# A change to a kernel

A Trainium2 kernel in raw Bass. Each change is traced through the code before it is run; then its result is given, and at the end why.

## The inputs

The reference program's inputs, by name, type and shape:

~~~text
x: float32 [3125, 64]
src: int32 [100000]
dst: int32 [100000]
edge_attr_32: float32 [100000, 32]
L0_gnn_u: float32 [64, 32]
L0_gnn_W1: float32 [160, 32]
L0_gnn_b1: float32 [32]
L0_gnn_W2: float32 [32, 32]
L0_gnn_b2: float32 [32]
L0_gnn_W3: float32 [32, 32]
L0_gnn_b3: float32 [32]
L0_gnn_W4: float32 [160, 32]
L0_gnn_b4: float32 [32]
L0_gnn_W5: float32 [32, 32]
L0_gnn_b5: float32 [32]
L0_gnn_W6: float32 [32, 64]
L0_gnn_b6: float32 [64]
L1_gnn_Wq0: float32 [64, 64]
L1_gnn_bq0: float32 [64]
L1_gnn_Wk0: float32 [64, 64]
L1_gnn_bk0: float32 [64]
L1_gnn_Wv0: float32 [64, 64]
L1_gnn_bv0: float32 [64]
L1_gnn_Ws0: float32 [64, 64]
L1_gnn_bs0: float32 [64]
L1_gnn_ln0_g: float32 [64]
L1_gnn_ln0_b: float32 [64]
L1_gnn_Wq: float32 [3, 64, 64]
L1_gnn_bq: float32 [3, 64]
L1_gnn_Wk: float32 [3, 64, 64]
L1_gnn_bk: float32 [3, 64]
L1_gnn_Wv: float32 [3, 64, 64]
L1_gnn_bv: float32 [3, 64]
L1_gnn_Ws: float32 [3, 64, 64]
L1_gnn_bs: float32 [3, 64]
L1_gnn_ln_g: float32 [3, 64]
L1_gnn_ln_b: float32 [3, 64]
L2_gnn_W1: float32 [4, 4]
L2_gnn_W2: float32 [16, 16]
L2_gnn_epsilons: float32 [4]
L2_gnn_mlp1_w: float32 [16, 128]
L2_gnn_mlp1_b: float32 [16]
L2_gnn_mlp2_w: float32 [6, 16]
L2_gnn_mlp2_b: float32 [6]
L3_gnn_attn_w: float32 [128, 1]
L3_gnn_lin_w: float32 [64, 128]
L3_gnn_lin_b: float32 [64]
~~~

## The kernel

This version passes the check below. Parts that the changes do not touch are left out, as marked.

~~~python
from contextlib import ExitStack, contextmanager
import numpy as np
import concourse.bass as bass
from concourse import mybir
from concourse.alu_op_type import AluOpType as ALU
F32 = mybir.dt.float32
I32 = mybir.dt.int32
U32 = mybir.dt.uint32
BF16 = mybir.dt.bfloat16
ACT = mybir.ActivationFunctionType
AX = mybir.AxisListType
ds = bass.ds
P = 128
N = 3125
F = 64
M = 32
NC = -(-N // P)
NP = NC * P
FULL = N // P
REST = N - FULL * P
E = 100000
BLK = 512
NB = 50
# ... lines 24 to 28 left out
PAD_NODE = N
# ... lines 30 to 36 left out
assert ND * DB >= N and EP >= E and ND * DB <= NP
class Steps:
    def __init__(self, eng, sem, base=0):
        self.eng, self.sem, self.base, self.n = eng, sem, base, 0
    def mark(self, ins):
        ins.then_inc(self.sem, 1)
        self.n += 1
    def do(self, ins):
        self.mark(ins)
        self.eng.wait_ge(self.sem, self.base + self.n)
class Phase:
# ... lines 48 to 50 left out
    def sb(self, name, shape, dt=F32):
        return self.ctx.enter_context(self.nc.sbuf_tensor(f"{self.name}_{name}", shape, dt))
    def ps(self, name, shape, dt=F32):
        return self.ctx.enter_context(self.nc.psum_tensor(f"{self.name}_{name}", shape, dt))
    def sem(self, name):
        self.sems.append(self.nc.alloc_semaphore(f"{self.name}_{name}"))
        return self.sems[-1]
# ... lines 58 to 62 left out
        ph = Phase(nc, ctx, name)
# ... lines 64 to 66 left out
def chunked(dram, lo=0, hi=NP):
    return dram[lo:hi, :].rearrange("(c p) f -> p c f", p=P)
# ... lines 69 to 82 left out
def setup_phase(nc, io, dram, keep):
    with phase(nc, "su") as ph:
# ... lines 85 to 100 left out
        away, has = ph.sb("away", [P, NC]), ph.sb("has", [P, NC])
        pp = ph.ps("pp", [P, 4, 512])
        cleared, loaded, consts, projected = (ph.sem(n) for n in ("cleared", "loaded", "consts", "projected"))
        last_in, zeroed, got_rows, idx_ready, copied = (ph.sem(n) for n in ("last_in", "zeroed", "got_rows", "idx_ready", "copied"))
        stored, dv, po, first_ready, spread = (ph.sem(n) for n in ("stored", "dv", "po", "first_ready", "spread"))
        spread_zero = ph.sem("spread_zero")
        block = ph.block()
        @block.sync
        def _(sp):
# ... lines 110 to 116 left out
            sp.dma_start(xT[:, 0:N], io["xT"]).then_inc(loaded, 16)
            sp.dma_start(keep["x"][:, 0:FULL, :], chunked(io["x"], 0, FULL * P)).then_inc(loaded, 16)
            sp.dma_start(keep["x"][0:REST, FULL, :], io["x"][FULL * P:N, :]).then_inc(loaded, 16)
# ... lines 120 to 125 left out
        def _(act):
# ... lines 127 to 131 left out
            for k in range(COUNTS // P // 4000):
                act.dma_start(counts[:, 4000 * k:4000 * (k + 1)], zeros[:, :]).then_inc(zeroed, 16)
            act.dma_start(dram["counts"][COUNTS:COUNTS + 4 * P, :].rearrange("(p q) o -> p (q o)", p=P), zeros[:, 0:4]).then_inc(zeroed, 16)
            act.wait_ge(zeroed, 16 * (COUNTS // P // 4000 + 1))
        @block.gpsimd
        def _(pool):
# ... lines 138 to 143 left out
            s.mark(pool.affine_select(out=keep["ident"][:, :], in_=keep["ident"][:, :], compare_op=ALU.not_equal,
                                      fill=1.0, base=0, pattern=[[-1, P]], channel_multiplier=1))
            tri = keep["earlier"][:, 3 * P:4 * P]
            s.mark(pool.affine_select(out=tri, in_=tri, compare_op=ALU.is_gt,
                                      fill=1.0, base=0, pattern=[[-1, P]], channel_multiplier=1))
            s.mark(pool.iota(nid_i[:, :], [[P, NC]], 0, 1))
            s.mark(pool.iota(dump_i[:, :], [[P, 4]], COUNTS, 1))
# ... lines 151 to 168 left out
        def _(dve):
# ... lines 170 to 175 left out
            s.mark(dve.tensor_copy(tile_last[:, :], tile_last_i[:, :]))
            s.mark(dve.tensor_copy(keep["dump"][:, :], dump_i[:, :]))
# ... lines 178 to 185 left out
            s.mark(dve.scalar_tensor_tensor(keep["key"][:, :], keep["dst"][:, :], float(NP), keep["src"][:, :],
# ... lines 187 to 195 left out
            for k, op in enumerate((ALU.is_lt, ALU.is_le)):
                s.mark(dve.tensor_tensor(below[:, k, :, :], rows[:, k, :, :],
                                         keep["nid"][:, :].rearrange("p (c o) -> p c o", o=1).to_broadcast([P, NC, P]), op))
            dve.wait_ge(dv, s.n)
            for k in range(2):
                s.mark(dve.tensor_reduce(in_row[:, k, :], below[:, k, :, :], AX.X, ALU.add))
            dve.wait_ge(dv, s.n)
            for k, out in enumerate((keep["first"], keep["last"])):
                s.mark(dve.scalar_tensor_tensor(out[:, :], bound_tile[:, k, :], float(P), in_row[:, k, :],
                                                ALU.mult, ALU.add))
            dve.wait_ge(dv, s.n)
            s.mark(dve.tensor_tensor(keep["degree"][:, :], keep["last"][:, :], keep["first"][:, :], ALU.subtract))
            s.do(dve.tensor_scalar(keep["last"][:, :], keep["last"][:, :], -1.0, None, ALU.add))
            s.mark(dve.tensor_scalar(keep["last_idx"][:, :], keep["last"][:, :], 0.0, None, ALU.max))
            s.mark(dve.tensor_scalar(away[:, :], keep["nid"][:, :], float(EP), None, ALU.add))
            s.do(dve.tensor_scalar(has[:, :], keep["degree"][:, :], 0.0, None, ALU.is_gt))
            s.do(dve.tensor_tensor(bound_tile[:, 0, :], keep["first"][:, :], away[:, :], ALU.subtract))
            s.do(dve.tensor_tensor(bound_tile[:, 0, :], bound_tile[:, 0, :], has[:, :], ALU.mult))
            dve.tensor_tensor(keep["first_idx"][:, :], bound_tile[:, 0, :], away[:, :], ALU.add).then_inc(first_ready, 1)
def message_phase(nc, io, dram, keep):
    with phase(nc, "ms") as ph:
# ... lines 217 to 230 left out
        same = ph.sb("same", [P, 4, 4 * P], BF16)
# ... lines 232 to 244 left out
        wz, weights, staged, keyed, keyfree, placed = (ph.sem(n) for n in ("wz", "weights", "staged", "keyed", "keyfree", "placed"))
        multiplied, mm1, mm2, mm3, act1, act2, act3 = (ph.sem(n) for n in ("multiplied", "mm1", "mm2", "mm3", "act1", "act2", "act3"))
        scanned, turned, masked, turned_out, out_st = (ph.sem(n) for n in ("scanned", "turned", "masked", "turned_out", "out_st"))
        counted, dv, ds0, rows_turned, spread = (ph.sem(n) for n in ("counted", "dv", "ds0", "rows_turned", "spread"))
        rows_in = [ph.sem(f"rows_in{u}") for u in range(2)]
        attr_in = [ph.sem(f"attr_in{u}") for u in range(2)]
        seq_in = [ph.sem(f"seq_in{u}") for u in range(2)]
        got = [[ph.sem(f"got{u}_{i}") for i in range(ST)] for u in range(2)]
# ... lines 253 to 257 left out
        def loop(eng, body, count=NB // 2):
            with eng.Fori(0, count - 1) as it:
                body(it, False)
            body(count - 1, True)
        @block.sync
        def _(sp):
            sp.wait_ge(wz, 1)
            k = 0
            for q in range(4):
                lo = M * q
                for w, b, ww, bb in ((w1, b1, io["L0_gnn_W1"][2 * F:2 * F + M, :], "L0_gnn_b1"),
                                     (w2, b2, io["L0_gnn_W2"], "L0_gnn_b2"), (w3, b3, io["L0_gnn_W3"], "L0_gnn_b3")):
                    sp.dma_start(w[lo:lo + M, lo:lo + M], ww).then_inc(weights, 16)
                    sp.dma_start(b[lo:lo + M, :], column(io[bb])).then_inc(weights, 16)
                    k += 2
            assert k == 24
            def load(b, at, u):
                for q in range(4):
                    sp.dma_start(first_rows[u][:, :, q, :], spread_d[q, b]).then_inc(rows_in[u], 16)
                sp.dma_start(attr[u][:, :], attr_d[:, ds(at, BLK)]).then_inc(attr_in[u], 16)
                for q in range(4):
                    sp.dma_start(seq[u][M * q:M * q + M, :],
                                 seq_d[q:q + 1, ds(at, BLK + 1)].to_broadcast([M, BLK + 1])).then_inc(seq_in[u], 16)
            load(0, 0, 0)
            load(1, BLK, 1)
            at, done = sp.alloc_register("edges_loaded"), sp.alloc_register("blocks_done")
            sp.reg_mov(at, BLK)
            sp.reg_mov(done, 0)
            with sp.Fori(0, NB // 2 - 1):
                for u in range(2):
                    sp.reg_add(at, at, BLK)
                    sp.reg_add(done, done, 1)
                    blocks = sp.snap(done)
# ... lines 291 to 294 left out
                    load(blocks + 1, sp.snap(at), u)
            sp.wait_ge(weights, 16 * 24)
        @block.gpsimd
        def _(pool):
            turn = pool.alloc_register("block_turn")
            sent = pool.alloc_register("tiles_counted")
            pool.reg_mov(turn, 0)
            pool.reg_mov(sent, 0)
            def body(it, last):
                for u in range(2):
                    pool.reg_add(turn, turn, 1)
                    now = pool.snap(turn)
                    pool.wait_ge(ds0, 1)
                    pool.wait_ge(placed, now)
                    pool.wait_ge(mm1, now)
                    for i in range(ST):
                        for q in range(4):
                            j = 4 * i + q
                            pool.indirect_dma_start(
                                dram["counts"], bass.IndirectOffsetOnAxis(place[u][:, j:j + 1].bitcast(U32), 0),
                                mult[u][:, j:j + 1], None, compute_op=ALU.add).then_inc(counted, 16)
                        for q in range(4):
                            pool.indirect_dma_start(
                                got_s[u][:, i, q, :], None, dram["table_src"],
                                bass.IndirectOffsetOnAxis(st_src[u][:, i, q:q + 1].bitcast(U32), 0)).then_inc(got[u][i], 16)
                        pool.reg_add(sent, sent, 64)
                        so_far = pool.snap(sent)
                        pool.wait_ge(ds0, 1)
                        pool.wait_ge(counted, so_far)
            with pool.Fori(0, NB // 2) as it:
                body(it, False)
        @block.vector
        def _(dve):
# ... lines 328 to 339 left out
            def places(b, u, s):
                dve.wait_ge(staged, b + 1)
                for i in range(ST):
# ... lines 343 to 349 left out
                    dve.sem_inc(keyfree, 1)
                keys, spare = st_key[u][:, :, :], keep["dump"][:, :].rearrange("p (o q) -> p o q", o=1).to_broadcast([P, ST, 4])
                far = moved[:, :].rearrange("p (i q) -> p i q", q=4)
                s.mark(dve.tensor_scalar(lead[:, :], mult[u][:, :], OFTEN, None, ALU.is_lt))
# ... lines 354 to 356 left out
            def along(b, u, s, it):
# ... lines 358 to 360 left out
                dve.sem_inc(masked, 1)
# ... lines 362 to 378 left out
            def body(it, last):
                for u in range(2):
                    b = it * 2 + u
                    if not (last and u == 1):
                        s = Steps(dve, dv, (b + 1) * PER)
                        stage(b + 1, 1 - u)
                        places(b + 1, 1 - u, s)
                        along(b + 1, 1 - u, s, it + u)
                        assert s.n == PER
                    scans(b, u)
                    dve.wait_ge(counted, (b + 1) * 16 * 4 * ST)
            loop(dve, body)
        @block.tensor
        def _(pe):
            pe.sem_inc(mm1, 2)
# ... lines 394 to 408 left out
            pe.sem_inc(keyfree, 2)
            keys(0, 0)
            turn_rows(0, 0, 0)
            def body(it, last):
                for u in range(2):
                    b = it * 2 + u
                    if not (last and u == 1):
                        keys(b + 1, 1 - u)
                        pe.wait_ge(spread, b + 1)
                        turn_rows(b + 1, 1 - u, it + u)
                    pe.wait_ge(attr_in[u], it * 16 + 16)
                    pe.matmul(p1[:, :], w1[:, :], attr[u][:, :], start=True, stop=False).then_inc(multiplied, 1)
                    pe.wait_ge(spread, b + 1)
                    pe.matmul(p1[:, :], keep["ident"][:, :], of_dst[u][:, :], start=False, stop=False)
                    for i in range(ST):
                        pe.wait_ge(got[u][i], it * 64 + 64)
                        ins = pe.matmul(p1[:, P * i:P * i + P], got_s[u][:, i, :, :].rearrange("p q m -> p (q m)"),
                                        keep["ident"][:, :], start=False, stop=(i == ST - 1))
                    ins.then_inc(mm1, 1)
                    pe.wait_ge(act1, b + 1)
                    pe.matmul(p2[:, :], w2[:, :], h1[:, :], start=True, stop=True).then_inc(mm2, 1)
                    pe.wait_ge(act2, b + 1)
                    pe.matmul(p3[:, :], w3[:, :], h2[:, :], start=True, stop=True).then_inc(mm3, 1)
                    pe.wait_ge(scanned, b + 1)
                    for of, to in ((run_sum, pts), (run_max, ptm)):
                        for i in range(ST):
                            ins = pe.transpose(to[:, P * i:P * i + P], of[u][:, P * i:P * i + P], keep["ident"][:, :])
                    ins.then_inc(turned, 1)
            loop(pe, body)
        @block.scalar
        def _(act):
            act.wait_ge(weights, 16 * 24)
            def body(it, last):
                for u in range(2):
                    b = it * 2 + u
                    act.wait_ge(mm1, b + 3)
                    act.activation(h1[:, :], p1[:, :], ACT.Relu, bias=b1[:, 0:1]).then_inc(act1, 1)
                    act.wait_ge(mm2, b + 1)
                    act.activation(h2[:, :], p2[:, :], ACT.Relu, bias=b2[:, 0:1]).then_inc(act2, 1)
                    act.wait_ge(mm3, b + 1)
                    act.activation(h3[:, :], p3[:, :], ACT.Identity, bias=b3[:, 0:1]).then_inc(act3, 1)
                    act.wait_ge(turned, b + 1)
                    for of, lo in ((pts, 0), (ptm, M)):
                        ins = act.activation(out_t[:, :, :, lo:lo + M],
                                             of[:, :].rearrange("p (i q m) -> p i q m", i=ST, q=4), ACT.Copy)
                    ins.then_inc(turned_out, 1)
                    act.wait_ge(turned_out, b + 1)
                    for q in range(4):
                        act.dma_start(quarter[q, b], out_t[:, :, q, :]).then_inc(out_st, 16)
                    act.wait_ge(out_st, b * 64 + 64)
            with act.Fori(0, NB // 2) as it:
                body(it, False)
def spread(col, f=F):
    return col.rearrange("p (c o) -> p c o", o=1).to_broadcast([P, NC, f])
def norm_scratch(ph):
    w = {k: ph.sb(f"ln_{k}", [P, NC]) for k in ("mean", "var", "dev", "rstd")}
    w["mid"], w["square"] = (ph.sb(f"ln_{k}", [P, NC, F]) for k in ("mid", "square"))
    w["has_var"], w["has_dev"] = ph.sem("ln_has_var"), ph.sem("ln_has_dev")
    return w
def norm_vector(dve, s, w, k, x, out):
# ... lines 469 to 476 left out
    s.mark(dve.tensor_tensor(out, w["mid"][:, :, :], spread(w["rstd"][:, :]), ALU.mult))
# ... lines 478 to 480 left out
def node_phase(nc, io, dram, keep):
    with phase(nc, "nd") as ph:
# ... lines 483 to 487 left out
        has, inv = ph.sb("has", [P, NC]), ph.sb("inv", [P, NC])
# ... lines 489 to 499 left out
        loaded, got, joined, turned, copied, mm, acted, dv, rows_in = (ph.sem(n) for n in (
# ... lines 501 to 522 left out
        def _(dve):
            s = Steps(dve, dv)
            s.mark(dve.memset(a5[M:M + 1, :], 1.0))
# ... lines 526 to 531 left out
            s.do(dve.tensor_scalar(has[:, :], keep["degree"][:, :], 0.0, None, ALU.is_gt))
            s.do(dve.tensor_tensor(inv[:, :], inv[:, :], has[:, :], ALU.mult))
            s.mark(dve.tensor_copy(cat[:, :, 0:F], keep["x"][:, :, :]))
# ... lines 535 to 544 left out
            dve.tensor_tensor(cat[:, :, F + M:P], runs[:, :, M:2 * M], spread(has[:, :], M), ALU.mult).then_inc(joined, 1)
# ... lines 546 to 585 left out
NS = -(-N // SW)
NG = -(-NC // 4)
BLOCKS = [(SW * b, min(SW, N - SW * b)) for b in range(NS)]
GROUPS = [[(k, min(P, N - P * k)) for k in range(4 * g, min(4 * g + 4, NC))] for g in range(NG)]
HALVES = [(0, 3 * SW), (3 * SW, N)]
AUG = F + 1
class Softmax:
    def __init__(self, nc, ph, dram, l, ring, ahead, counts=False):
        self.l, self.ring, self.ahead, self.counts = l, ring, ahead, counts
        self.buffers = 4 if counts else 2
        self.unroll = max(ring, self.buffers)
        self.counts_d = dram["counts"][0:COUNTS, :].rearrange("(c p s) o -> c p (s o)", p=P, s=NP)[:, :, 0:N]
        self.logs_d = dram["logs"].rearrange("(c p) s -> c p s", p=P)
        self.logs = [ph.sb(f"logs{k}", [P, N]) for k in range(self.buffers)]
        self.xs = [ph.sb(f"xs{u}", [P, N]) for u in range(ring)]
        self.esT = ph.sb("esT", [P, NC, P])
        self.v = ph.sb("v", [P, NC, AUG])
        self.sums = ph.sb("sums", [P, NC * AUG])
        self.den = ph.sb("den", [P, NC])
        self.peaks = ph.sb("peaks", [P, NS])
        self.neg = [ph.sb(f"neg{u}", [P, 1]) for u in range(2)]
        self.pa = ph.ps("pa", [P, 8, SW])
        self.flat = self.pa[:, :, :].rearrange("p b n -> p (b n)")
# ... lines 609 to 614 stand in the diff
            ph.sem(n) for n in ("ready", "peaked", "negated", "exped", "turned_es", "even", "odd", "weighed", "summed"))
    def loop(self, eng, body):
        turns = (NC - self.ahead) // self.unroll
        with eng.Fori(0, turns) as it:
            for i in range(self.unroll):
                body(it * self.unroll + i, i)
        for c in range(turns * self.unroll, NC):
            body(c, c % self.unroll)
    def has(self, c):
        return type(c) is not int or c < NC
    def load(self, sp):
        of, n = (self.counts_d if self.counts else self.logs_d), self.buffers
        for k in range(n):
            sp.dma_start(self.logs[k][:, :], of[k]).then_inc(self.logs_in[k], 16)
        used, done, stores = (sp.alloc_register(f"{name}{self.l}") for name in ("logs_used", "chunks_done", "logs_stored"))
        sp.reg_mov(used, 0)
        sp.reg_mov(done, 0)
        sp.reg_mov(stores, 0)
        def again(k, more=True):
            sp.reg_add(used, used, NS)
            sp.reg_add(done, done, 1)
            n_used, n_done = sp.snap(used), sp.snap(done)
            if self.counts:
                if k == 0:
                    sp.reg_add(stores, stores, 16)
                n_stored = sp.snap(stores)
                sp.wait_ge(self.ready, 1)
                sp.wait_ge(self.evened, n_done * 2)
                sp.dma_start(self.logs_d[n_done - 1], self.logs[k][:, :]).then_inc(self.stored[k], 16)
            if more:
                sp.wait_ge(self.ready, 1)
                sp.wait_ge(self.peaked, n_used)
                if self.counts:
                    sp.wait_ge(self.stored[k], n_stored)
                sp.dma_start(self.logs[k][:, :], of[n_done + (n - 1)]).then_inc(self.logs_in[k], 16)
        with sp.Fori(0, (NC - n) // n):
            for k in range(n):
                again(k)
        for c in range((NC - n) // n * n, NC):
            if c + n < NC:
                again(c % n)
            elif self.counts:
                again(c % n, more=False)
# ... lines 658 to 674 stand in the diff
    def vector_logs(self, dve, c, i, halves=(0, 1)):
        for h in halves:
# ... lines 677 to 686 stand in the diff
        for g in range(NG + 2):
            if g < NG:
                for j, (k, m) in enumerate(GROUPS[g]):
                    ins = pe.transpose(self.pa[0:m, 3 + g % 3, P * j:P * j + P], self.xs[i % self.ring][:, P * k:P * k + m], ident)
                ins.then_inc(self.turned_es, 1)
            if g >= 2:
                w = g - 2
                if w % 2:
                    pe.wait_ge(self.odd, c * (NG // 2) + w // 2 + 1)
                else:
                    pe.wait_ge(self.even, c * (NG - NG // 2) + w // 2 + 1)
                for k, m in GROUPS[w]:
                    ins = pe.matmul(self.pa[:, 6 + i % 2, 0:AUG], self.esT[0:m, k, :], self.v[0:m, k, :],
                                    start=(k == 0), stop=(k == NC - 1))
        ins.then_inc(self.weighed, 1)
    def group(self, g):
        k, m = GROUPS[g][0]
        n = len(GROUPS[g])
        return self.esT[0:m, k:k + n, :].rearrange("p k n -> p (k n)"), self.pa[0:m, 3 + g % 3, 0:P * n]
# ... lines 706 to 718 left out
    def vector_counters(self, dve):
        self.blocks, self.loads, self.outs = (dve.alloc_register(f"{n}{self.l}") for n in ("blocks", "loads", "outs"))
        for r in (self.blocks, self.loads, self.outs):
            dve.reg_mov(r, 0)
    def vector_peak(self, dve, c, i, scores, scored, prepare=lambda b: None, between=lambda b: None):
        u, xs, logs = i % 2, self.xs[i % self.ring], self.logs[i % self.buffers]
        if self.counts:
            dve.reg_add(self.loads, self.loads, 2)
        elif u == 0:
            dve.reg_add(self.loads, self.loads, 16)
        prepare(0)
        for b, (lo, m) in enumerate(BLOCKS):
            if b + 1 < NS:
                prepare(b + 1)
            dve.reg_add(self.blocks, self.blocks, 1)
            n = dve.snap(self.blocks)
            n_in = dve.snap(self.loads)
            dve.wait_ge(self.ready, 1)
            if b == 0:
                dve.wait_ge(self.evened if self.counts else self.logs_in[u], n_in)
            dve.wait_ge(scored, n)
            dve.tensor_tensor_reduce(xs[:, lo:lo + m], scores(b, lo, m), logs[:, lo:lo + m],
# ... lines 741 to 751 left out
    def vector_out(self, dve, c, i):
        dve.reg_add(self.outs, self.outs, 1)
        n = dve.snap(self.outs)
        dve.wait_ge(self.ready, 1)
        dve.wait_ge(self.weighed, n)
        dve.tensor_copy(self.sums[:, ds(c * AUG, AUG)], self.pa[:, 6 + i % 2, 0:AUG]).then_inc(self.summed, 1)
    def vector_mean(self, dve, s, out):
        dve.wait_ge(self.summed, NC + 2)
        sums = self.sums[:, :].rearrange("p (c f) -> p c f", f=AUG)
        s.do(dve.tensor_scalar(self.den[:, :], sums[:, :, F], 1e-30, None, ALU.max))
        s.do(dve.reciprocal(self.den[:, :], self.den[:, :]))
        s.mark(dve.tensor_tensor(out, sums[:, :, 0:F], spread(self.den[:, :]), ALU.mult))
def conv_phase(nc, io, dram, keep, l):
    with phase(nc, f"c{l}") as ph:
        kT, qT = ph.sb("kT", [P, NP]), ph.sb("qT", [P, NP + P])
        wq, wk, wvs = ph.sb("wq", [P, F]), ph.sb("wk", [P, F]), ph.sb("wvs", [P, 2 * F])
        q_st = [ph.sb(f"q_st{u}", [P, P]) for u in range(2)]
        res, agg = ph.sb("res", [P, NC, F]), ph.sb("agg", [P, NC, F])
        gain, offset = ph.sb("gain", [P, F]), ph.sb("offset", [P, F])
        w = norm_scratch(ph)
        sm = Softmax(nc, ph, dram, l, ring=2, ahead=2 if l == 0 else 1, counts=(l == 0))
        sm.dv = ph.sem("peak_steps")
        v, pa, flat = sm.v, sm.pa, sm.flat
# ... lines 775 to 781 stand in the diff
            B = {k: io[f"L1_gnn_b{k}0"] for k in "qkvs"}
            g_d, b_d = io["L1_gnn_ln0_g"], io["L1_gnn_ln0_b"]
        else:
            W = {k: io[f"L1_gnn_W{k}"][l - 1] for k in "qkvs"}
            B = {k: io[f"L1_gnn_b{k}"][l - 1, :] for k in "qkvs"}
            g_d, b_d = io["L1_gnn_ln_g"][l - 1, :], io["L1_gnn_ln_b"][l - 1, :]
        h = keep["x"] if l == 0 else keep["h"]
        @block.sync
        def _(sp):
            sp.wait_ge(blank, 1)
            for to, of in ((wq, "q"), (wk, "k")):
                sp.dma_start(to[0:F, :], W[of]).then_inc(loaded, 16)
                sp.dma_start(to[F:AUG, :], row(B[of])).then_inc(loaded, 16)
            for lo, of in ((0, "v"), (F, "s")):
                sp.dma_start(wvs[0:F, lo:lo + F], W[of]).then_inc(loaded, 16)
                sp.dma_start(wvs[F:AUG, lo:lo + F], row(B[of])).then_inc(loaded, 16)
            sp.dma_start(gain[:, :], row(g_d).to_broadcast([P, F])).then_inc(loaded, 16)
            sp.dma_start(offset[:, :], row(b_d).to_broadcast([P, F])).then_inc(loaded, 16)
            sm.load(sp)
        @block.gpsimd
        def _(pool):
            pool.memset(kT[F:P, :], 0.0).then_inc(zeroed, 1)
# ... lines 804 to 809 stand in the diff
                ins = pe.transpose(flat[0:F, P * c:P * c + P], h[:, c, :], keep["ident"][:, :])
            ins.then_inc(turned, 1)
            pe.wait_ge(loaded, 16 * 10)
            pe.wait_ge(copied, 1)
            for n, weight in enumerate((wq, wk)):
                if n:
                    pe.wait_ge(acted, n)
                for k in range(0, NP, SW):
                    m = min(SW, NP - k)
                    ins = pe.matmul(flat[0:F, k:k + m], weight[:, :], hT[:, k:k + m], start=True, stop=True)
                ins.then_inc(mm, 1)
            pe.wait_ge(acted, 2)
            for c in range(NC):
                ins = pe.matmul(flat[:, P * c:P * c + P], hT[:, P * c:P * c + P], wvs[:, :], start=True, stop=True)
# ... lines 824 to 835 stand in the diff
                for b, (lo, m) in enumerate(BLOCKS):
                    if b == 0 and not first:
                        pe.wait_ge(sm.peaked, c * NS)
                    elif b >= 3:
                        pe.wait_ge(sm.peaked, c * NS + b - 2)
                    pe.matmul(pa[:, b % 3, 0:m], q_st[u][:, :], kT[:, lo:lo + m], start=True, stop=True).then_inc(scored, 1)
            scores(0, 0, first=True)
            def body(c, i):
# ... lines 844 to 858 stand in the diff
                ins = dve.memset(t[F:P, :], 0.0)
            ins.then_inc(blank, 1)
            dve.memset(hT[F:P, :], 1.0)
# ... lines 862 to 867 stand in the diff
            dve.tensor_copy(hT[0:F, :], flat[0:F, 0:NP]).then_inc(copied, 1)
            dve.wait_ge(mm, 3)
            vs = flat[:, 0:NC * P].rearrange("p (c f) -> p c f", f=P)
            dve.tensor_copy(v[:, :, 0:F], vs[:, :, 0:F])
            dve.tensor_copy(res[:, :, :], vs[:, :, F:P]).then_inc(copied, 1)
# ... lines 873 to 881 stand in the diff
            sm.vector_peak(dve, 0, 0, of_block, scored)
            def body(c, i):
                u = i % 2
                if sm.has(c + 1):
                    sm.vector_peak(dve, c + 1, i + 1, of_block, scored)
                if l == 0 and sm.has(c + 2):
                    sm.vector_odd(dve, c, [1, 3])
# ... lines 889 to 902 stand in the diff
            if l:
                s.do(dve.tensor_tensor(res[:, :, :], res[:, :, :], h[:, :, :], ALU.add))
            norm_vector(dve, s, w, 1, res[:, :, :], agg[:, :, :])
            dve.wait_ge(dv, s.n)
            def per_feature(vec):
                return vec[:, :].rearrange("p (o f) -> p o f", o=1).to_broadcast([P, NC, F])
            dve.wait_ge(loaded, 16 * 10)
            s.do(dve.tensor_tensor(agg[:, :, :], agg[:, :, :], per_feature(gain), ALU.mult))
            s.do(dve.tensor_tensor(agg[:, :, :], agg[:, :, :], per_feature(offset), ALU.add))
            s.do(dve.tensor_scalar(keep["h"][:, :, :], agg[:, :, :], 0.0, None, ALU.max))
            if l == 3:
                s.do(dve.tensor_tensor(res[:, :, :], keep["x"][:, :, :], keep["h"][:, :, :], ALU.add))
                norm_vector(dve, s, w, 2, res[:, :, :], keep["x"][:, :, :])
        @block.scalar
        def _(act):
            act.wait_ge(mm, 1)
            act.activation(qT[0:F, 0:NP], flat[0:F, 0:NP], ACT.Copy, scale=float(F) ** -0.5).then_inc(acted, 1)
# ... lines 920 to 922 left out
            act.wait_ge(zeroed, 4)
# ... lines 924 to 931 left out
            def body(c, i):
                u = i % 2
                if sm.has(c + 1):
                    act.wait_ge(scored, (c + 1) * NS)
                    stage(c + 2, u)
                if l == 0 and sm.has(c + 2):
                    sm.scalar_even(act, c, [0])
                    sm.scalar_logs(act, c + 2, i + 2, [0])
                    sm.scalar_even(act, c, [2])
                    sm.scalar_logs(act, c + 2, i + 2, [1])
                    sm.scalar_even(act, c, [4, 6])
                else:
                    sm.scalar_even(act, c)
                if sm.has(c + 1):
                    sm.scalar_exp(act, c + 1, i + 1)
            sm.loop(act, body)
# ... lines 948 to 958 left out
def sheaf_tables_phase(nc, io, dram, keep):
    with phase(nc, "st") as ph:
        xT, yT, zT = (ph.sb(n, [F, NP]) for n in ("xT", "yT", "zT"))
        w1c = ph.sb("w1c", [F, D4])
        same = ph.sb("same", [F, H16])
# ... lines 964 to 968 left out
        zero, loaded, turned, copied, mm, rooted, dv, stored, spread = (ph.sem(n) for n in (
# ... lines 970 to 973 left out
        def _(sp):
# ... lines 975 to 979 left out
            for d in range(D4):
                lo = H16 * d
                sp.dma_start(w2x[lo:lo + H16, lo:lo + H16], io["L2_gnn_W2"]).then_inc(loaded, 16)
# ... lines 983 to 1008 left out
        def _(act):
            act.activation(root[:, :], keep["out_deg"][:, :], ACT.Sqrt).then_inc(rooted, 1)
        @block.vector
        def _(dve):
# ... lines 1013 to 1027 left out
            s.mark(dve.tensor_copy(src_tab[:, :, 2 * H16 + F], keep["dis"][:, :]))
# ... lines 1029 to 1033 left out
def sheaf_phase(nc, io, dram, keep):
    with phase(nc, "sh") as ph:
# ... lines 1036 to 1067 left out
        (zero, loaded, ready, staged, messaged, zed, zined, hidden, parred, filled, sized, rooted, turned, scanned, backed,
         copied, stored, masked, rows_turned, spread, dv) = (ph.sem(n) for n in (
             "zero", "loaded", "ready", "staged", "messaged", "zed", "zined", "hidden", "parred", "filled", "sized", "rooted",
             "turned", "scanned", "backed", "copied", "stored", "masked", "rows_turned", "spread", "dv"))
        got = [ph.sem(f"got{u}") for u in range(2)]
        seq_in = [ph.sem(f"seq_in{u}") for u in range(2)]
        rows_in = [ph.sem(f"rows_in{u}") for u in range(2)]
# ... lines 1075 to 1079 left out
        def loop(eng, body):
            body(1, 1, 0)
            with eng.Fori(0, HB // 2 - 1) as it:
                body(it * 2 + 2, 0, it)
                body(it * 2 + 3, 1, it + 1)
            body(HB - 1, 0, HB // 2 - 1)
            body(HB, 1, HB // 2)
# ... lines 1087 to 1089 left out
        def _(sp):
# ... lines 1091 to 1096 left out
            def load(b, at, u):
                for k in range(4):
                    of = io["dst_seq"][k:k + 1, ds(at, SBLK + 1)]
# ... lines 1100 to 1105 left out
            at, done, masks = (sp.alloc_register(n) for n in ("sheaf_edges_at", "sheaf_blocks_done", "sheaf_masks_done"))
            sp.reg_mov(at, SBLK)
            sp.reg_mov(done, 0)
            sp.reg_mov(masks, 0)
            def again(u):
                sp.reg_add(at, at, SBLK)
                sp.reg_add(done, done, 1)
                sp.reg_add(masks, masks, 3)
                n_done, n_masks = sp.snap(done), sp.snap(masks)
# ... lines 1115 to 1117 left out
                load(n_done + 1, sp.snap(at), u)
# ... lines 1119 to 1123 left out
        def _(pool):
            turn = pool.alloc_register("sheaf_turn")
            pool.reg_mov(turn, 0)
            def body(n, u, it):
                pool.reg_add(turn, turn, 1)
                now = pool.snap(turn)
                pool.wait_ge(ready, 1)
                pool.wait_ge(staged, now)
                pool.wait_ge(messaged, now)
                for i in range(SB):
                    for k in range(4):
                        pool.indirect_dma_start(
                            got_s[u][:, 4 * i + k, :], None, dram["sheaf_src"],
                            bass.IndirectOffsetOnAxis(st_src[u][:, i, k:k + 1].bitcast(U32), 0)).then_inc(got[u], 16)
            loop(pool, body)
        @block.vector
        def _(dve):
# ... lines 1141 to 1149 left out
            ins.then_inc(ready, 1)
            dve.wait_ge(ready, 1)
# ... lines 1152 to 1155 left out
            dve.tensor_tensor(zin[:, 0:NC, :], keep["src_tab"][:, :, 0:M], keep["dst_tab"][:, :, :], ALU.add).then_inc(ready, 1)
            dve.wait_ge(ready, 2)
            dve.sem_inc(messaged, 1)
# ... lines 1159 to 1170 left out
            def messages(n, u, s):
                dve.wait_ge(parred, n + 1)
                for to, at, lo, hi in ((q, 0, 0, 3), (tri, 1, 3, 5), (tri, 2, 5, 6)):
                    w = hi - lo
                    s.mark(dve.tensor_tensor(to[:, :, at, 4 - w:4], entries[:, :, lo:hi],
                                             bias2[:, lo:hi].rearrange("p (o k) -> p o k", o=1).to_broadcast([P, MT, w]), ALU.add))
                dve.wait_ge(dv, s.base + s.n)
                dve.sem_inc(filled, 1)
                left = tri
                for k in range(4):
                    m = 3 - k
                    a = q[:, :, k:k + 1, :]
                    if k == 0:
                        s.mark(dve.tensor_tensor(prod[:, :, 0:1, :], a, a, ALU.mult))
# ... lines 1185 to 1198 left out
                dve.sem_inc(sized, 1)
                both = q[:, :, :, :].rearrange("p (t v) c r -> p t v (c r)", v=2)
                ue, ve = both[:, :, 0, :], both[:, :, 1, :]
                for a in range(4):
                    s.mark(dve.tensor_tensor(
# ... lines 1204 to 1206 left out
                s.mark(dve.tensor_reduce(g[:, :, :], gprod[:, :, :, :].rearrange("p t a (b k) -> p t (a b) k", k=4), AX.X, ALU.add))
# ... lines 1208 to 1224 left out
                dve.sem_inc(messaged, 1)
# ... lines 1226 to 1233 left out
            def body(n, u, it):
                dve.wait_ge(got[u], it * 512 + 512)
                if not is_block(n, HB - 1, HB):
                    stage(n + 1, u)
                if not is_block(n, HB):
                    along(n + 1, 1 - u, it + (1 - u))
                s = Steps(dve, dv, n * PER + 1)
                messages(n, u, s)
                assert s.n == PER
                for j, (k, h) in enumerate(PIECES):
                    dve.wait_ge(turned, n * 4 + j - 3)
                    dve.tensor_tensor_scan(run[k][h][:, :], cont2[k][u][:, 512 * h:512 * h + 512], pin[j % 2][:, :],
                                           run[k][1 - h][:, 511:512], ALU.mult, ALU.add).then_inc(scanned, 1)
                    dve.wait_ge(scanned, n * 4 + j - 3)
            loop(dve, body)
        @block.tensor
        def _(pe):
            pe.wait_ge(loaded, 16 * 17)
            pe.wait_ge(ready, 2)
# ... lines 1253 to 1279 left out
            pe.sem_inc(copied, 1)
            def body(n, u, it):
                if not is_block(n, HB):
                    turn_rows(n + 1, 1 - u, it + (1 - u))
                    hidden_and_entries(n + 1, 1 - u)
                pe.wait_ge(messaged, n + 2)
                def to_scan(j):
                    k, h = PIECES[j]
                    for i in range(4 * h, 4 * h + 4):
                        ins = pe.transpose(pin[j % 2][:, P * (i % 4):P * (i % 4) + P],
                                           msg[:, 4 * i + 2 * k:4 * i + 2 * k + 2, :].rearrange("p t f -> p (t f)"),
                                           keep["ident"][:, :])
                    ins.then_inc(turned, 1)
                to_scan(0)
                to_scan(1)
                for j, (k, h) in enumerate(PIECES):
                    pe.wait_ge(scanned, n * 4 + j - 3)
                    if j + 2 < len(PIECES):
                        to_scan(j + 2)
                    pe.wait_ge(copied, n * 4 + j - 3)
                    for i in range(4):
                        ins = pe.transpose(pout[:, P * i:P * i + P], run[k][h][:, P * i:P * i + P], keep["ident"][:, :])
                    ins.then_inc(backed, 1)
            loop(pe, body)
        @block.scalar
        def _(act):
# ... lines 1306 to 1319 left out
            def body(n, u, it):
                roots(n)
                if not is_block(n, HB):
                    sources(n + 1, 1 - u, it + (1 - u))
                    hide(n + 1)
                if not is_block(n, 1):
                    act.wait_ge(stored, n * 64 - 64)
                for j, (k, h) in enumerate(PIECES):
                    act.wait_ge(backed, n * 4 + j - 3)
                    act.activation(out_t[:, 4 * h:4 * h + 4, 2 * k:2 * k + 2, :],
                                   pout[:, :].rearrange("p (i k f) -> p i k f", i=4, k=2), ACT.Copy).then_inc(copied, 1)
                act.wait_ge(copied, n * 4 + 1)
                for k in range(4):
                    act.dma_start(sums_d[k, n - 1], out_t[:, :, k, :]).then_inc(stored, 16)
            loop(act, body)
            act.wait_ge(stored, HB * 64)
def sheaf_node_phase(nc, io, dram, keep):
    with phase(nc, "sn") as ph:
        agg = ph.sb("agg", [P, NC, F])
        edge_rows = ph.sb("edge_rows", [P, 3, F])
        across, has = ph.sb("across", [P, 3, NC]), ph.sb("has", [P, NC])
# ... lines 1341 to 1343 left out
        loaded, got, dv, lowered, grew, tanhed = (ph.sem(n) for n in ("loaded", "got", "dv", "lowered", "grew", "tanhed"))
# ... lines 1345 to 1357 left out
        def _(dve):
# ... lines 1359 to 1362 left out
            s.do(dve.tensor_scalar(has[:, :], keep["degree"][:, :], 0.0, None, ALU.is_gt))
# ... lines 1364 to 1369 left out
            s.do(dve.tensor_tensor(agg[:, :, :], agg[:, :, :], spread(has[:, :]), ALU.mult))
# ... lines 1371 to 1376 left out
            for d in range(D4):
                s.mark(dve.tensor_scalar(part[:, :, H16 * d:H16 * d + H16], keep["x"][:, :, H16 * d:H16 * d + H16],
# ... lines 1379 to 1391 left out
def attention_phase(nc, io, dram, keep, out):
    with phase(nc, "at") as ph:
# ... lines 1394 to 1396 left out
        src_all, src_low = ph.sb("src_all", [P, NP]), ph.sb("src_low", [P, N])
# ... lines 1398 to 1402 left out
        sm = Softmax(nc, ph, dram, "a", ring=4, ahead=3)
        fT = sm.esT[0:F, :, :].rearrange("p k n -> p (k n)")
        sm.dv = ph.sem("peak_steps")
        v, pa, flat = sm.v, sm.pa, sm.flat
        (loaded, turned, copied, mm, low_made, relued, scored, dv, joined, back, normed, done) = (ph.sem(n) for n in (
# ... lines 1408 to 1410 left out
        def _(sp):
# ... lines 1412 to 1417 left out
            sp.dma_start(chunked(out, 0, FULL * P), keep["x"][:, 0:FULL, :]).then_inc(done, 16)
            sp.dma_start(out[FULL * P:N, :], keep["x"][0:REST, FULL, :]).then_inc(done, 16)
            sp.wait_ge(done, 32)
        @block.tensor
        def _(pe):
# ... lines 1423 to 1427 left out
            for c in range(NC):
                pe.matmul(pa[:, 7, c:c + 1], fT[:, P * c:P * c + P], wa[:, 1:2], start=True, stop=True)
# ... lines 1430 to 1435 left out
            pe.sem_inc(sm.summed, 2)
            sm.loop(pe, lambda c, i: sm.weigh(pe, keep["ident"][:, :], c, i))
            pe.wait_ge(sm.summed, NC + 2)
# ... lines 1439 to 1447 left out
        def _(dve):
# ... lines 1449 to 1451 left out
            dve.tensor_copy(v[:, :, 0:F], keep["x"][:, :, :]).then_inc(sm.ready, 1)
# ... lines 1453 to 1455 left out
            dve.tensor_copy(col[:, 0:NC], pa[:, 7, 0:NC])
# ... lines 1457 to 1459 left out
            def peak(c, i, between=lambda b: None):
                xs = sm.xs[i % 4]
                def prepare(b):
                    lo, m = BLOCKS[b]
                    if b == 0:
                        dve.wait_ge(relued, c + 1)
                    dve.scalar_tensor_tensor(xs[:, lo:lo + m], xs[:, lo:lo + m], 1.0 - SLOPE, src_low[:, lo:lo + m],
                                             ALU.mult, ALU.add).then_inc(scored, 1)
                sm.vector_peak(dve, c, i, lambda b, lo, m: xs[:, lo:lo + m], scored, prepare, between)
            peak(0, 0)
            peak(1, 1)
            def body(c, i):
                copy_after = {1: [1], 3: [3], 5: [5]}
                if sm.has(c + 2):
                    peak(c + 2, i + 2, lambda b: sm.vector_odd(dve, c, copy_after.get(b, [])))
                else:
                    sm.vector_odd(dve, c)
                sm.vector_out(dve, c, i)
            sm.loop(dve, body)
# ... lines 1479 to 1481 left out
            dve.sem_inc(joined, 1)
# ... lines 1483 to 1490 left out
            dve.sem_inc(normed, 1)
        @block.scalar
        def _(act):
            act.wait_ge(mm, 1)
            act.wait_ge(copied, 2)
            act.activation(src_low[:, :], flat[:, 0:N], ACT.Copy, scale=SLOPE).then_inc(low_made, 1)
            def relu(c, i, halves=(0, 1)):
                for h in halves:
                    lo, hi = HALVES[h]
                    ins = act.activation(sm.xs[i % 4][:, lo:hi], src_all[:, lo:hi], ACT.Relu,
# ... lines 1501 to 1506 left out
            def body(c, i):
                for k in range(4):
                    sm.scalar_even(act, c, [2 * k])
                    if k < 2:
                        if sm.has(c + 1):
                            sm.scalar_exp(act, c + 1, i + 1, [k])
                    elif sm.has(c + 3):
                        relu(c + 3, i + 3, [k - 2])
            sm.loop(act, body)
            norm_scalar(act, w, 1)
def program(nc, io, out):
    def scratch(name, shape, dt=F32):
        return nc.dram_tensor(name, shape, dt, kind="Internal").ap()
    dram = {
        "table_src": scratch("table_src", (NP, M)), "table_dst": scratch("table_dst", (NP, M)),
        "counts": scratch("counts", (COUNTS + 4 * P, 1)), "runs": scratch("runs", (EP, 2 * M)),
        "logs": scratch("logs", (NP, N)),
# ... lines 1524 to 1527 left out
    with ExitStack() as ctx:
        def sb(name, shape, dt=F32):
            return ctx.enter_context(nc.sbuf_tensor(name, shape, dt))
        keep = {n: sb(n, [P, NC]) for n in ("nid", "first", "last", "degree", "out_deg")}
# ... lines 1532 to 1553 left out
SHAPE = (N, F)
# ... lines 1555 to 1590 left out
~~~

## The check

Each version is built for the chip and then run in the instruction-level simulator with its race detector on. The run must end, and the outputs must be finite and agree with the reference within bounds. A version can fail by a data race, a semaphore race, a deadlock, NaN or inf, wrong values, a read of memory that it has not written, or a refusal by the build. The simulator fills memory that was never written with NaN and refuses most reads of bytes that still belong to an earlier tile.

## Change 1, to the kernel above

~~~diff
--- before.py
+++ after.py
@@ -609,6 +609,7 @@
         self.logs_in = [ph.sem(f"logs_in{k}") for k in range(self.buffers)]
         if counts:
             self.tiny, self.ones = ph.sb("tiny", [P, 1]), ph.sb("ones", [P, 1])
+            self.leaving = ph.sb("leaving", [P, N])
             self.rows_summed, self.logged, self.evened = (ph.sem(n) for n in ("rows_summed", "logged", "evened"))
             self.stored = [ph.sem(f"stored{k}") for k in range(self.buffers)]
         self.ready, self.peaked, self.negated, self.exped, self.turned_es, self.even, self.odd, self.weighed, self.summed = (
@@ -658,17 +659,33 @@
         if self.counts:
             for k in range(n):
                 sp.wait_ge(self.stored[k], 16 * len(range(k, NC, n)))
-    def sum_rows(self, pe, i, n_in):
-        k_in = i % self.buffers
-        pe.wait_ge(self.logs_in[k_in], n_in)
+    def pool_sums(self, pool):
+        pool.wait_ge(self.ready, 1)
+        pool.sem_inc(self.rows_summed, 1)
+        turn, loads = pool.alloc_register("sum_turn"), pool.alloc_register("sum_loads")
+        pool.reg_mov(turn, 0)
+        pool.reg_mov(loads, 0)
+        def body(c, i):
+            pool.reg_add(turn, turn, 1)
+            if i == 0:
+                pool.reg_add(loads, loads, 16)
+            now, n_in = pool.snap(turn), pool.snap(loads)
+            pool.wait_ge(self.ready, 1)
+            pool.wait_ge(self.rows_summed, now)
+            pool.wait_ge(self.logs_in[i], n_in)
+            pool.tensor_tensor(self.leaving[:, :], self.leaving[:, :], self.logs[i][:, :], ALU.add).then_inc(self.rows_summed, 1)
+        self.loop(pool, body)
+    def leave(self, pe):
+        pe.wait_ge(self.rows_summed, NC + 1)
+        pe.wait_ge(self.summed, NC + 2)
         for k in range(NC):
             m = min(P, N - P * k)
-            ins = pe.matmul(self.pa[0:m, 6 + i % 2, P + k:P + k + 1], self.logs[k_in][:, P * k:P * k + m], self.ones[:, :],
+            ins = pe.matmul(self.pa[0:m, 7, P + k:P + k + 1], self.leaving[:, P * k:P * k + m], self.ones[:, :],
                             start=True, stop=True)
-        ins.then_inc(self.rows_summed, 1)
+        ins.then_inc(self.weighed, 1)
     def scalar_logs(self, act, c, i, halves=(0, 1)):
         if 0 in halves:
-            act.wait_ge(self.rows_summed, c + 1)
+            act.wait_ge(self.rows_summed, c + 2)
         for h in halves:
             part = self.logs[i % self.buffers][:, HALVES[h][0]:HALVES[h][1]]
             act.activation(part, part, ACT.Ln, bias=self.tiny[:, 0:1], scale=float(np.e)).then_inc(self.logged, 1)
@@ -677,10 +694,6 @@
             dve.wait_ge(self.logged, c * 2 + h + 1)
             part = self.logs[i % self.buffers][:, HALVES[h][0]:HALVES[h][1]]
             dve.scalar_tensor_tensor(part, part, OFF, part, ALU.mult, ALU.min).then_inc(self.evened, 1)
-    def vector_degree(self, dve, out_deg, u):
-        at = self.pa[:, 6 + u, P:P + NC]
-        dve.tensor_tensor(out_deg[:, 0:FULL], out_deg[:, 0:FULL], at[:, 0:FULL], ALU.add)
-        return dve.tensor_tensor(out_deg[0:REST, FULL:NC], out_deg[0:REST, FULL:NC], at[0:REST, FULL:NC], ALU.add)
     def weigh(self, pe, ident, c, i):
         pe.wait_ge(self.exped, c + 1)
         pe.wait_ge(self.summed, c + 1)
@@ -775,7 +788,6 @@
         hT = sm.esT[:, :, :].rearrange("p k n -> p (k n)")
         (blank, zeroed, loaded, turned, copied, mm, acted, staged, scored, dv) = (ph.sem(n) for n in (
             "blank", "zeroed", "loaded", "turned", "copied", "mm", "acted", "staged", "scored", "dv"))
-        degreed = ph.sem("degreed")
         block = ph.block()
         if l == 0:
             W = {k: io[f"L1_gnn_W{k}0"] for k in "qkvs"}
@@ -804,6 +816,9 @@
             for u in range(2):
                 pool.memset(q_st[u][F:P, :], 0.0).then_inc(zeroed, 1)
             pool.memset(qT[0:F, NP:NP + P], 0.0).then_inc(zeroed, 1)
+            if l == 0:
+                pool.wait_ge(zeroed, 4)
+                sm.pool_sums(pool)
         @block.tensor
         def _(pe):
             for c in range(NC):
@@ -824,12 +839,6 @@
             ins.then_inc(mm, 1)
             pe.wait_ge(copied, 2)
             pe.wait_ge(zeroed, 4)
-            if l == 0:
-                counts_in = pe.alloc_register("counts_in")
-                pe.reg_mov(counts_in, 16)
-                sm.sum_rows(pe, 0, 16)
-                sm.sum_rows(pe, 1, 16)
-                pe.wait_ge(degreed, 2)
             pe.sem_inc(sm.summed, 2)
             def scores(c, u, first=False):
                 pe.wait_ge(staged, c + 1)
@@ -844,15 +853,10 @@
                 u = i % 2
                 if sm.has(c + 1):
                     scores(c + 1, 1 - u)
-                if l == 0 and sm.has(c + 2):
-                    if i == 2:
-                        pe.reg_add(counts_in, counts_in, 16)
-                    n_in = pe.snap(counts_in)
-                    pe.wait_ge(sm.summed, c + 1)
-                    pe.wait_ge(degreed, c + 2)
-                    sm.sum_rows(pe, i + 2, n_in)
                 sm.weigh(pe, keep["ident"][:, :], c, i)
             sm.loop(pe, body)
+            if l == 0:
+                sm.leave(pe)
         @block.vector
         def _(dve):
             for t in (wq, wk, wvs):
@@ -862,6 +866,7 @@
             if l == 0:
                 dve.memset(sm.tiny[:, :], 1e-18)
                 dve.memset(sm.ones[:, :], 1.0)
+                dve.memset(sm.leaving[:, :], 0.0)
                 dve.memset(keep["out_deg"][:, :], 1.0)
             dve.memset(v[:, :, F:AUG], 1.0).then_inc(sm.ready, 1)
             dve.wait_ge(turned, 1)
@@ -873,9 +878,6 @@
             sm.vector_counters(dve)
             if l == 0:
                 for u in range(2):
-                    dve.wait_ge(sm.rows_summed, u + 1)
-                    sm.vector_degree(dve, keep["out_deg"], u).then_inc(degreed, 1)
-                    dve.wait_ge(degreed, u + 1)
                     sm.vector_logs(dve, u, u)
             def of_block(b, lo, m):
                 return pa[:, b % 3, 0:m]
@@ -889,14 +891,15 @@
                     sm.vector_logs(dve, c + 2, i + 2, [0])
                     sm.vector_odd(dve, c, [5])
                     sm.vector_logs(dve, c + 2, i + 2, [1])
-                    dve.wait_ge(sm.weighed, c + 1)
-                    dve.wait_ge(degreed, c + 2)
-                    sm.vector_degree(dve, keep["out_deg"], u).then_inc(degreed, 1)
                 else:
                     sm.vector_odd(dve, c)
                 sm.vector_out(dve, c, u)
             sm.loop(dve, body)
             s = Steps(dve, dv)
+            if l == 0:
+                dve.wait_ge(sm.weighed, NC + 1)
+                for m, lo, hi in ((P, 0, FULL), (REST, FULL, NC)):
+                    s.mark(dve.tensor_scalar(keep["out_deg"][0:m, lo:hi], pa[0:m, 7, P + lo:P + hi], 1.0, None, ALU.add))
             sm.vector_mean(dve, s, agg[:, :, :])
             dve.wait_ge(dv, s.n)
             s.do(dve.tensor_tensor(res[:, :, :], res[:, :, :], agg[:, :, :], ALU.add))
~~~

### Trace

1. The hunks in diff order.
- `Softmax.__init__`: adds SBUF tensor `leaving` [P, N] F32 (12,500 bytes per partition), only with `counts`.
- `sum_rows` is replaced by `pool_sums` (GpSimd, `rows_summed`, `logs_in`) and `leave` (PE, bank 7 columns 128 to 152, `weighed`). The wait in `scalar_logs` goes from `c + 1` to `c + 2`.
- `vector_degree` is removed.
- The semaphore `degreed` is removed.
- The gpsimd block of `conv_phase` calls `pool_sums` when l is 0.
- The PE block loses the two leading `sum_rows`, the `degreed` waits and the loop's sums. It gains `leave` after the loop.
- The vector block gains `memset(sm.leaving)` and loses its degree adds and their waits. It gains two `tensor_scalar` into `out_deg` after the loop.

2. Space. In conv 0 the large tensors are logs 50,000, xs 25,000, esT 12,800, v 6,500, sums 6,500, kT 12,800, qT 13,312, res and agg 12,800, mid and square 12,800 and leaving 12,500, which is 165,012 bytes. Weights, gain, offset, `q_st` and small columns add about 3 KB. Most of the kept tensors are declared in left-out lines, so the whole total cannot be formed. The kept names that are printed (x, h, src, dst, key, tables, ident, earlier) suggest roughly 39 KB, giving about 207,000 against roughly 212,992 usable. This leaves a residual risk and is not a finding.

3. `rows_summed` values. GpSimd waits for `ready`, then `sem_inc` makes the value 1. Trip c=0 has `now`=1: the wait passes and the add makes it 2. Trip c=10 waits for 11 and makes 12. Trip c=24 waits for 25 and makes 26. After chunk c the value is c+2, which is what `scalar_logs` awaits, and 26 is NC+1, which `leave` awaits. Every increment after the first is attached to an add that waited for the preceding value, so no two increments can meet one wait.

4. Loop indices and `logs_in`. With ring 2, buffers 4 and ahead 2, `unroll` is 4 and `turns` is (25-2)//4 = 5. The `Fori` covers c=0..19 with i=0..3, and the tail covers c=20..24 with i=0,1,2,3,0. Could `self.logs[i]` run past four buffers? The body uses i itself, not i+2, so the index stays in 0..3. `loads` is raised at i=0: 16 for c=0..3, 48 for c=8..11, 96 for c=20..23 and 112 for c=24. Buffer 0 receives chunks 0,4,...,24, seven loads, 112. Buffer 3 receives chunks 3,...,23, six loads, 96. Both agree. A second load of a buffer cannot mix into the count: SP reissues only after `peaked` for the old chunk, which comes after `evened`, `logged` and `rows_summed`.

5. Is GpSimd's read of `logs[i]` ordered against its overwriters? ACT rewrites the buffer in place after `wait_ge(self.rows_summed, c + 2)`, which is the completion of that add. ACT's half 1 follows half 0 in its strict FIFO. DVE writes after `logged`. The SP store only reads, and the reload comes after `peaked` and `stored`. Closed.

6. The accumulator `leaving`. Its first bytes come from `dve.memset(sm.leaving[:, :], 0.0)`, issued before the memset of `v` that increments `ready`. The Trainium skill describes the DVE queue as strict FIFO, with the next operation not starting until the pipe empties. GpSimd waits for `ready` before its first add. Each later add reads what the previous one wrote, and the skill warns that consecutive Pool instructions are no barrier. Here `wait_ge(self.rows_summed, now)` waits for the previous add's own completion, so that warning is met. The add has SBUF operands only, all F32 and all starting at partition 0. GpSimd never touches PSUM, so the operands are legal. The shared port with DVE costs time only.

7. `pool.wait_ge(zeroed, 4)`: kT, two `q_st` and qT give four increments, the number ACT and PE already await. No cycle arises.

8. PE prologue. The removed `degreed` wait protected only the sums in banks 6 and 7. Before `scores(0, 0, first=True)`, `copied` 2 covers DVE's reads of `flat` and `acted` 2 covers ACT's. No PE instruction reads `logs` any more.

9. PE loop. The removed `pe.wait_ge(sm.summed, c + 1)` is repeated inside `weigh` before bank 6 or 7 is rewritten. With the initial `sem_inc(sm.summed, 2)`, chunk c waits for c+1, meaning `vector_out` of chunk c-2 is done. That was the last reader of the same bank.

10. `leave`. `summed` ends at 2+25 = 27 = NC+2, reached when DVE has copied chunk 24 out. Bank 7 was last written by chunk 23 and read by `vector_out` 23, so it is idle. Matmul k writes column 128+k, with m=128 for k=0..23 and m=3125-3072=53 for k=24. The last slice is 3072:3125, inside `leaving`. All have `start=True`. The skill says this clears the bits of the bank and not the data, so the earlier columns stay. Nothing accumulates across the matmuls. `ones` was set before `ready`, which lies behind `copied` on the PE's path.

11. Does the wait on `weighed` deadlock? The 25 weighs give 25 and `leave` gives 26. DVE waits for 26 only after its loop, hence after its last `summed` increment, so PE can get through. GpSimd needs only loads, whose gates are DVE and ACT work on earlier chunks. For chunk 4 SP needs `peaked` for chunk 0 and the store of chunk 0, neither of which needs chunk 4. `vector_out` waits for 1..25 and cannot be satisfied early by the 26th increment, since PE issues it after `summed` 27. The `weighed` uses that may stand in left-out lines are not visible.

12. The new DVE reads: `pa[0:128, 7, 128:152]` and `pa[0:53, 7, 152:153]`, exactly what the matmuls wrote. Each has one PSUM input and an immediate. The outputs are `out_deg[0:128, 0:24]` and `[0:53, 24:25]`; the remainder keeps the memset's 1.0. No rows of column 152 beyond 53 are read. The write over the memset is long after `ready`, with a cross-engine chain in between. The engines do not collide in bank 7, because PE's last matmul is complete.

13. Values. The old form was 1 plus the sum over chunks of column sums. The new form sums chunks elementwise, then sums partitions, then adds 1. The counts are small integers and both forms cover the same rows and columns, so the result is the same in fp32.

14. Steps on `dv`. Two marks make `s.n` 2 when l is 0. `vector_mean` then waits for 3 after its first `do`, and `dve.wait_ge(dv, s.n)` uses the running count. No printed wait on this `dv` has a fixed number.

15. DVE's removed waits. `vector_logs` still waits for `logged`, and `vector_out` still waits for `weighed`. `out_deg` is read only in a later phase. All uses of `degreed` are gone with its definition.

16. Weighing. No printed line leads to a fault. The riskiest new access is GpSimd's repeated read and write of `leaving` and its read of `logs[i]` beside ACT's in-place logarithm. It is closed by `pool.wait_ge(self.rows_summed, now)` and `act.wait_ge(self.rows_summed, c + 2)`. What remains is the SBUF total, which the left-out declarations keep open. The forecast is a pass.

Verdict before the run: it passes the check (chance of passing: 85 in 100).

### Result

The version passed the check.

## Why change 1 passed

A near version failed with a data race:

~~~text
RaceCondition: Serialization hazard (Pool instruction with Q7 core 0 writing SBUF partitions 64-79 then Pool instruction with Q7 core 4 writing SBUF partitions 64-79): the earlier instruction is Pool instruction #1717 and engine Pool is only synchronized with Pool instructions through #1714 when the current instruction issues; two Q7 cores both reading, or both writing, the same 16 SBUF partitions at the same time can corrupt data and hang the Pool engine (seen on trn2 hardware). Make the Pool engine wait for the earlier instruction's completion before it issues the current one.
Earlier instruction:
[cut]
~~~

From that version to this one:

~~~diff
--- before.py
+++ after.py
@@ -661,6 +661,6 @@
                 sp.wait_ge(self.stored[k], 16 * len(range(k, NC, n)))
     def pool_sums(self, pool):
-        ins = pool.memset(self.leaving[:, :], 0.0)
-        ins.then_inc(self.rows_summed, 1)
+        pool.wait_ge(self.ready, 1)
+        pool.sem_inc(self.rows_summed, 1)
         turn, loads = pool.alloc_register("sum_turn"), pool.alloc_register("sum_loads")
         pool.reg_mov(turn, 0)
@@ -818,4 +818,5 @@
             pool.memset(qT[0:F, NP:NP + P], 0.0).then_inc(zeroed, 1)
             if l == 0:
+                pool.wait_ge(zeroed, 4)
                 sm.pool_sums(pool)
         @block.tensor
@@ -866,4 +867,5 @@
                 dve.memset(sm.tiny[:, :], 1e-18)
                 dve.memset(sm.ones[:, :], 1.0)
+                dve.memset(sm.leaving[:, :], 0.0)
                 dve.memset(keep["out_deg"][:, :], 1.0)
             dve.memset(v[:, :, F:AUG], 1.0).then_inc(sm.ready, 1)
~~~

The easiest place to break is GpSimd's first full-height instruction after its opening memsets. `pool.memset(q_st[u][F:P, :], 0.0)` starts at partition 64, so Q7 core 0 writes 64-79. An instruction on `leaving` starts at partition 0, so core 4 handles 64-79. Program order does not separate the cores.

The near version issued `ins = pool.memset(self.leaving[:, :], 0.0)` with no wait. Its message names exactly that shift: core 0, then core 4, on partitions 64-79. The earlier #1717 is likely the second `q_st` memset; the message does not name the buffer.

In this version `pool.wait_ge(zeroed, 4)` makes all four opening memsets complete before the first `tensor_tensor`. `ready` alone would not do that, since the Vector engine increments it. Moving the zeroing to `dve.memset(sm.leaving[:, :], 0.0)` removes the offending Pool write, but the add would still have core 4 on 64-79; dropping only the wait is not run.

In the kernel before the change, `qT[0:F, ...]` touched only partitions 0-63 after the writes to 64-127, so that mix of start partitions never overlapped. Between adds, `pool.wait_ge(self.rows_summed, now)` orders the cores.

The trace in hindsight. The forecast was right, but its reasons missed the main risk. Step 7 counted `zeroed` correctly to 4, yet checked only for a cycle and did not ask which Pool writes the wait orders. Step 6 applied the Pool warning only to successive adds, and step 16 named other accesses as riskiest.

Step 6 is false in "the next operation not starting until the pipe empties": the skill says an op that is not held starts earlier, and that DRAIN is no visibility fence. The memsets of `leaving` and `v` both start at partition 0. The checker accepted that order; the chip was not run.

Step 2's 165,012 bytes recounts correctly; its 39 KB of kept tensors was a guess, and the build settles that doubt. Step 13's small counts rest on left-out inputs.

To carry over. When GpSimd work starting at partition 0 is added after Pool memsets starting at partition 64, map each instruction's cores from its own start partition. Where different cores meet on the same 16 partitions, look for a wait on the earlier instruction's completion.
